# A change to a kernel

A Trainium2 kernel in raw Bass. Each change is traced through the code before it is run; then its result is given, and at the end why.

## The inputs

The reference program's inputs, by name, type and shape:

~~~text
L0_attn_hidden_states: float32 [16, 512, 256]
L0_attn_qkv_w: float32 [768, 256]
L0_attn_q_norm_w: float32 [256]
L0_attn_k_norm_w: float32 [256]
L0_attn_lr_proj_w: float32 [12, 256]
L0_attn_lr_proj_b: float32 [12]
L0_attn_w0: float32 [4, 128, 64]
L0_attn_w1: float32 [4, 64, 128]
L0_attn_w2: float32 [4, 128, 64]
L0_ffn_centroids: float32 [16, 256]
L0_ffn_expert_biases: float32 [16]
L0_ffn_Wr: float32 [16, 256, 256]
L0_ffn_br: float32 [16, 256]
L0_ffn_Ws: float32 [2, 256, 256]
L0_ffn_bs: float32 [2, 256]
L1_attn_gamma: float32 [256]
L1_attn_w_qkv: float32 [256, 3072]
L1_attn_w_out: float32 [1024, 256]
L1_ffn_weight: float32 [256, 256]
L1_ffn_alpha: float32 [1]
L1_ffn_bias: float32 [256]
~~~

## The kernel

This version passes the check below. Parts that the changes do not touch are left out, as marked.

~~~python
from contextlib import ExitStack
import concourse.bass as bass
from concourse import mybir
F32 = mybir.dt.float32
F32R = mybir.dt.float32r
ALU = mybir.AluOpType
ACT = mybir.ActivationFunctionType
AX = mybir.AxisListType
P = 128
D = 256
KD = D // P
NE = 16
NS = 2
FH, FD, FM = 4, 64, 128
H, DH = 16, 64
S = 512
TB = S // P
HP = H // 2
U = 2
GU = TB // U
TOP = 2
class Step:
    def __init__(self, reg, scale, const):
        self.reg, self.scale, self.const = reg, scale, const
    def __add__(self, d):
        return Step(self.reg, self.scale, self.const + d)
    def slot(self, ring):
        assert self.reg is None or self.scale % ring == 0
        return self.const % ring
    def within(self, lo, hi):
        return True if self.reg is not None else lo <= self.const < hi
    def times(self, per, k=0):
        base = per * self.const + k
        return base if self.reg is None else self.reg * (self.scale * per) + base
def after(eng, sem, per, step, k):
    value = step.times(per, k)
    if step.reg is not None:
        assert step.scale * per + per * step.const + k > 0
        eng.wait_ge(sem, value)
    elif value > 0:
        eng.wait_ge(sem, value)
class Early:
    def __init__(self, nc, ctx):
        self.halves = [ctx.enter_context(nc.sbuf_tensor(f"w_{p}", [P, KD * NE * D], F32R)) for p in ("hi", "lo")]
        n, m = KD * 3 * H * DH, HP * D
        assert n + m == KD * NE * D
        self.wqkv = [w[:, 0:n].rearrange("p (k n) -> p k n", k=KD) for w in self.halves]
        self.wout = [w[:, n:n + m].rearrange("p (q n) -> p q n", q=HP) for w in self.halves]
        self.xT = [ctx.enter_context(nc.sbuf_tensor(f"xT_{p}", [P, KD, S], F32R)) for p in ("hi", "lo")]
        self.outs = ctx.enter_context(nc.sbuf_tensor("outs", [P, 2, S], F32))
        self.gamma1 = ctx.enter_context(nc.sbuf_tensor("gamma1", [P, KD], F32))
        self.xt_in, self.gamma_in, self.xh_act, self.xl_dve = [
            ctx.enter_context(nc.semaphore(n)) for n in ("xt_in", "gamma_in", "xh_act", "xl_dve")]
class Kept:
    def __init__(self, nc, ctx, tiles, jobs):
        def sb(name, shape, dt=F32):
            return ctx.enter_context(nc.sbuf_tensor(name, shape, dt))
        self.place = sb("place", [P, TOP, tiles], mybir.dt.uint32)
        self.place_f = sb("place_f", [P, TOP, tiles])
        self.step = sb("step", [P, NE])
        self.share = [sb(f"share{k}", [P, tiles]) for k in range(TOP)]
        self.ident = sb("ident_f", [P, P])
        self.ident_r = sb("ident_r", [P, P], F32R)
        self.wtern = sb("wtern", [P, KD, D])
        self.alpha_bc = sb("alpha_bc", [P, 1])
        self.table = sb("table", [1, 2 * 2 * P], mybir.dt.uint32)
class Ahead:
    RING = 6
    def __init__(self, nc, ctx, io, part):
        self.acc = ctx.enter_context(nc.sbuf_tensor("acc_s", [P, self.RING, U, D], F32))
        self.x = ctx.enter_context(nc.sbuf_tensor("x_s", [P, self.RING, U, D], F32))
        self.a_in = [ctx.enter_context(nc.semaphore(f"a_in{i}_s")) for i in range(self.RING)]
        self.part = part
        self.x_dram = io["x"].rearrange("(u t p) d -> u p t d", t=U, p=P)
    def load(self, sp, u):
        g, half = u // GU, u % GU * U * P
        sp.dma_start(self.acc[:, u % self.RING], self.part[g * GU:(g + 1) * GU].rearrange("m p a b -> p m (a b)")[:, :, half:half + U * P]
                     ).then_inc(self.a_in[u % self.RING], 16)
        sp.dma_start(self.x[:, u % self.RING], self.x_dram[u]).then_inc(self.a_in[u % self.RING], 16)
class Second:
    def __init__(self, nc, ctx, io, early):
        self.raw = ctx.enter_context(nc.sbuf_tensor("w_raw", [P, 2 * NE * D], F32))
        self.w_in = [ctx.enter_context(nc.semaphore(f"w_in{i}")) for i in range(2)]
# ... lines 84 to 94 left out
    def load(self, sp, i):
        at, source = self.sources[i]
        to = self.raw[:, at] if i < KD else self.raw[:, at].rearrange("p (q n) -> p q n", n=D)
        sp.dma_start(to, source).then_inc(self.w_in[min(i, KD) // KD], 16)
def need(eng, sem, per, n, k):
    if per * n + k > 0 and n >= 0:
        eng.wait_ge(sem, per * n + k)
def route(nc, io, rows, part, region, jobs, kept, ahead, wr, raw, bias_bc):
    x_dram = io["x"].rearrange("(g t p) d -> g p t d", t=TB, p=P)
    GN = x_dram.shape[0]
    NU = GN * GU
    XR, XN, XT, RW = 3, 5, 8, 2
    spare = rows.shape[0] - NE * region
    with ExitStack() as ctx:
        def sb(name, shape, dt=F32):
            return ctx.enter_context(nc.sbuf_tensor(f"{name}_a", shape, dt))
        def sem(name):
            return ctx.enter_context(nc.semaphore(f"{name}_a"))
        def bank(name, n=1):
            return ctx.enter_context(nc.psum_tensor(f"{name}_a", [P, n, 512], F32))
# ... lines 115 to 128 left out
        before = sb("before", [P, P], F32R)
        behind = sb("behind", [P, P], F32R)
        every = sb("every", [P, P], F32R)
# ... lines 132 to 143 left out
        mv = sb("mv", [P, 2, TB, 2])
        rstd = sb("rstd", [P, 2, 3, TB])
        xt = sb("xt", [P, XT, U, KD, P])
        qw = sb("qw", [P, 3, U, D])
# ... lines 148 to 154 left out
        score = sb("score", [P, 2, TB, NE])
        expo = sb("expo", [P, 2, TB, NE])
        prob = sb("prob", [P, 2, TB, NE])
        work = sb("work", [P, 2, TB, NE])
        one = sb("one", [P, 2, TOP, TB, NE])
        mask = sb("mask", [P, 2, TB, NE], F32R)
        small = sb("small", [P, 2, 5, TB])
        spot = sb("spot", [P, 2, TB, NE])
# ... lines 163 to 171 left out
        psB = bank("psB")
        psC = bank("psC")
        small_in = [sem(f"small_in{i}") for i in range(7)]
        raw_in = [sem(f"raw_in{i}") for i in range(RW)]
        x_in = [sem(f"x_in{i}") for i in range(XR)]
        stored = [sem(f"stored{i}") for i in range(2)]
        sent = [sem(f"sent{i}") for i in range(XN)]
        (const_in, const_pool, const_dve, w1_act, wr_act, wr_dve, tern_dve, tern_pe, ln_dve, ln_pool, ln_act, t_pe,
         t_act, r_pe, r_act, r_dve, z_pool, zs_dve, zq_dve, q_pe, q_act, g_pe, g_act, g_dve, b_pe, b_act,
         rt_dve, rt_act, c_pe, tb_dve, ends_in) = map(sem, (
             "const_in", "const_pool", "const_dve", "w1_act", "wr_act", "wr_dve", "tern_dve", "tern_pe", "ln_dve", "ln_pool",
             "ln_act", "t_pe", "t_act", "r_pe", "r_act", "r_dve", "z_pool", "zs_dve", "zq_dve", "q_pe", "q_act",
             "g_pe", "g_act", "g_dve", "b_pe", "b_act", "rt_dve", "rt_act", "c_pe", "tb_dve",
             "ends_in"))
        IN_Q, IN_0, IN_2, IN_1, IN_S, IN_B, IN_T = range(7)
        ROUTE = 19
        POOL_CONST = 4 + 3 + 1 + 2 + 3 + 4 - 1
        def in_tiles(ap, n):
            return ap.unsqueeze(1).to_broadcast([P, n, ap.shape[-1]])
        def halves(ap):
            return ap.rearrange("(k p) n -> p k n", p=P)
        def weights_of_experts(c):
            return slice(None), c // 8, slice(c % 8 * NE * D // 8, (c % 8 + 1) * NE * D // 8)
# ... lines 195 to 197 left out
        def _(sp):
            def load_x(g):
                if g < GN:
                    need(sp, ln_act, TB, g - XR, TB)
                    sp.dma_start(x[:, g % XR], x_dram[g]).then_inc(x_in[g % XR], 16)
# ... lines 203 to 221 left out
            for v in steps:
# ... lines 223 to 226 left out
                if v == NU - 1:
                    sp.wait_ge(tb_dve, 1)
                    for h in range(2):
                        at = nc.values_load_multi_w_load_instructions(
                            ends_u[0:1, h * 8:(h + 1) * 8], engines=[mybir.EngineType.SP], min_val=0, max_val=NE * region - P,
                            skip_runtime_bounds_check_because="an end is a region's base and a count of at most N rows", bass_reorder=False)[1]
                        for e in range(8):
                            sp.dma_start(rows[bass.ds(at[e], P), :], zeros[:]).then_inc(ends_in, 16)
# ... lines 235 to 249 left out
            for r in range(XN):
                sp.wait_ge(sent[r], 16 * TOP * TB * len(range(r, GN, XN)))
            sp.wait_ge(ends_in, 16 * (NE + spare // P + 2 + 1))
            for r in range(2):
                sp.wait_ge(stored[r], 16 * (NU // 2))
        @block.gpsimd
        def _(g):
            own = [0]
            def const(ins):
                ins.then_inc(const_pool, 1)
                own[0] += 1
# ... lines 261 to 280 left out
            def scatter(v, which):
                q, first = (v - 1) // 2, TB * ((v - 1) % 2)
                if 0 <= q < GN:
                    need(g, rt_dve, ROUTE, q, ROUTE)
                    for i in which:
                        t, k = (first + i) // TOP, (first + i) % TOP
                        n = q * TB + t
                        g.indirect_dma_start(out=rows[:, :], out_offset=bass.IndirectOffsetOnAxis(
                            ap=kept.place[:, k, n:n + 1], axis=0), in_=xn[:, q % XN, t], in_offset=None).then_inc(sent[q % XN], 16)
            for v in steps:
                f2 = v + 2
                if 0 <= f2 < NU:
# ... lines 293 to 297 left out
                    g.tensor_tensor(roots[:, f2 % 4].rearrange("p a b -> p (a b)"), sums[:, f2 % 4].rearrange("p a b -> p (a b)"),
                                    power[:, 1, 0:U * (FH + 1)], ALU.pow).then_inc(z_pool, 1)
                if v % 2 == 1 and 0 <= (v + 5) // 2 < GN:
                    a = (v + 5) // 2
                    need(g, ln_dve, 9, a, 8)
                    need(g, ln_act, TB, a - 2, TB)
                    g.tensor_tensor(rstd[:, a % 2, 0], mv[:, a % 2, :, 1], eps[:, 0:TB], ALU.add).then_inc(ln_pool, 1)
                    need(g, ln_pool, 2, a, 1)
                    g.tensor_tensor(rstd[:, a % 2, 1], rstd[:, a % 2, 0], power[:, 0, 0:TB], ALU.pow).then_inc(ln_pool, 1)
                scatter(v, range(4))
        @block.scalar
        def _(a):
            def rest_of_weights():
                a.wait_ge(small_in[IN_1], 16)
                a.activation(w1[:], raw_1[:], ACT.Copy, scale=0.5).then_inc(w1_act, 1)
            def hidden_tanh(u, p):
                c = 2 * u + p
                need(a, g_pe, 1, c, 1)
                need(a, b_pe, KD, u // GU - 2, p + 1)
                a.activation(th[:, c % 8], psG[:, :, 0:U * P], ACT.Tanh, scale=0.5).then_inc(g_act, 1)
            for v in steps:
                f1, f3, f4 = v + 1, v + 3, v + 4
                if 0 <= v < NU:
                    hidden_tanh(v, 0)
                if 0 <= f4 < NU:
                    need(a, t_pe, 1, f4, 1)
                    need(a, b_pe, KD, (f4 - XT) // GU, KD)
                    a.activation(xt[:, f4 % XT].rearrange("p a b c -> p (a b c)"), psT[:, 0], ACT.Copy).then_inc(t_act, 1)
                u = v - 2
                if 0 <= u < NU:
                    need(a, b_pe, 1, u, 1)
                    if u >= 2:
                        a.wait_ge(stored[u % 2], 16 * (u // 2))
                    if u == 0:
                        a.wait_ge(tern_dve, 6)
                    a.activation(acc[:, u % 2].rearrange("p a b -> p (a b)"), psB[:, 0], ACT.Identity,
                                 bias=mean_b[:, u % KD:u % KD + 1]).then_inc(b_act, 1)
                if 0 <= f3 < NU:
                    need(a, r_pe, 1, f3, 1)
                    need(a, z_pool, 2, f3 - 4, 2)
                    need(a, r_act, 3, f3 - 2, 2)
                    for t in range(U):
                        a.activation(junk[:, f3 % 2, t], psR[:, t, 0:D], ACT.Square, scale=float(D) ** -0.5,
                                     accum_out=sums[:, f3 % 4, t, FH:FH + 1]).then_inc(r_act, 1)
                if 0 <= v < NU:
                    hidden_tanh(v, 1)
                if 0 <= f3 < NU:
                    need(a, r_dve, 2, f3, 1)
                    need(a, zs_dve, 1, f3 - 2, 1)
                    a.activation(z2[:, f3 % 2], qw[:, f3 % 3], ACT.Square).then_inc(r_act, 1)
                if 0 <= f1 < NU:
                    need(a, q_pe, 1, f1, 1)
                    need(a, g_pe, 2, f1 - 2, 2)
                    a.activation(qt[:, f1 % 2].rearrange("p a b c -> p (a b c)"), psQ[:, 0], ACT.Copy).then_inc(q_act, 1)
                if v % 2 == 1 and 0 <= (v + 5) // 2 < GN:
                    g = (v + 5) // 2
                    need(a, ln_dve, 9, g, 9)
                    if g >= XN:
                        a.wait_ge(sent[g % XN], 16 * TOP * TB * (g // XN))
                        need(a, t_pe, 1, GU * (g - XN) + GU - 1, 1)
                    for t in range(TB):
                        a.activation(xn[:, g % XN, t], x[:, g % XR, t], ACT.Identity, bias=rstd[:, g % 2, 2, t:t + 1],
                                     scale=rstd[:, g % 2, 1, t:t + 1]).then_inc(ln_act, 1)
                q = (v + 2) // 2
                if v % 2 == 0 and 0 <= q < GN:
                    need(a, rt_dve, ROUTE, q, 2)
                    a.activation(expo[:, q % 2], expo[:, q % 2], ACT.Exp).then_inc(rt_act, 1)
                if v == -5:
                    rest_of_weights()
                c = v - 2
                if 0 <= c < 16:
                    a.wait_ge(raw_in[c % RW], 16 * (c // RW + 1))
                    a.activation(wr[0][weights_of_experts(c)], raw[:, c % RW], ACT.Copy).then_inc(wr_act, 1)
        @block.vector
        def _(v_):
            v = v_
            own = [0]
            def chain(ins):
                ins.then_inc(tern_dve, 1)
                own[0] += 1
                v.wait_ge(tern_dve, own[0])
            def rest_of_weights():
                v.wait_ge(small_in[IN_S], 32)
                chain(v.tensor_tensor(wshare[:], raw_s[:, :, 0], raw_s[:, :, 1], ALU.add))
                chain(v.tensor_scalar(wshare[:], wshare[:], 1.0 / NS, None, ALU.mult))
                for k in range(KD):
                    chain(v.tensor_tensor(wshare[:, k, k * P:(k + 1) * P], wshare[:, k, k * P:(k + 1) * P], kept.ident[:], ALU.add))
                v.wait_ge(small_in[IN_B], 16 * NS * KD)
                chain(v.tensor_tensor(mean_b[:], raw_b[:, :, 0], raw_b[:, :, 1], ALU.add))
                chain(v.tensor_scalar(mean_b[:], mean_b[:], 1.0 / NS, None, ALU.mult))
            def ternary_delta():
                v.wait_ge(small_in[IN_T], 16)
                chain(v.tensor_reduce(delta[:, 0:1], raw_t[:].rearrange("p k n -> p (k n)"), AX.X, ALU.add, apply_absolute_value=True))
            def ternary():
                v.wait_ge(tern_pe, 1)
                chain(v.tensor_scalar(delta[:, 1:2], psB[:, 0, 0:1], 1.0 / (D * D), 0.7, ALU.mult, ALU.mult))
                chain(v.tensor_scalar(delta[:, 2:3], delta[:, 1:2], -1.0, None, ALU.mult))
                chain(v.tensor_scalar(tern[:, 0], raw_t[:], delta[:, 1:2], None, ALU.is_gt))
                chain(v.tensor_scalar(tern[:, 1], raw_t[:], delta[:, 2:3], None, ALU.is_lt))
                chain(v.tensor_tensor(kept.wtern[:], tern[:, 0], tern[:, 1], ALU.subtract))
            def hidden_product(u, p):
                c = 2 * u + p
                need(v, g_act, 1, c, 1)
                v.scalar_tensor_tensor(out=th[:, c % 8], in0=th[:, c % 8], scalar=1.0, in1=psG[:, :, 0:U * P],
                                       op0=ALU.add, op1=ALU.mult).then_inc(g_dve, 1)
                need(v, g_dve, 2, c, 1)
                v.tensor_tensor(th[:, c % 8], th[:, c % 8], psG[:, :, U * P:2 * U * P], ALU.mult).then_inc(g_dve, 1)
            def route_op(q, k, ins):
                ins.then_inc(rt_dve, 1)
                need(v, rt_dve, ROUTE, q, k)
            def over_tiles(ap):
                return ap.unsqueeze(2).to_broadcast([P, TB, NE])
            def highest(q):
                s, r = small[:, q % 2], q % 2
                need(v, r_dve, 1, GU * q + GU - 1, 1)
                route_op(q, 1, v.tensor_reduce(s[:, 0], score[:, r], AX.X, ALU.max))
                route_op(q, 2, v.tensor_tensor(expo[:, r], score[:, r], over_tiles(s[:, 0]), ALU.subtract))
            def choose(q):
                s, r = small[:, q % 2], q % 2
                here = slice(q * TB, (q + 1) * TB)
                need(v, rt_act, 1, q, 1)
                route_op(q, 3, v.tensor_reduce(s[:, 1], expo[:, r], AX.X, ALU.add))
                route_op(q, 4, v.reciprocal(kept.share[0][:, here], s[:, 1]))
                route_op(q, 5, v.tensor_tensor(prob[:, r], expo[:, r], over_tiles(kept.share[0][:, here]), ALU.mult))
                route_op(q, 6, v.scalar_tensor_tensor(out=work[:, r], in0=expo[:, r], scalar=1.0, in1=in_tiles(rank_up[:], TB),
                                                      op0=ALU.is_ge, op1=ALU.mult))
                route_op(q, 7, v.tensor_reduce(s[:, 3], work[:, r], AX.X, ALU.max))
                need(v, c_pe, 2, q - 2, 2)
                route_op(q, 8, v.tensor_tensor(one[:, r, 0], in_tiles(rank_up[:], TB), over_tiles(s[:, 3]), ALU.is_equal))
            def choose_second(q):
                s, r = small[:, q % 2], q % 2
                here = slice(q * TB, (q + 1) * TB)
                route_op(q, 9, v.scalar_tensor_tensor(out=prob[:, r], in0=one[:, r, 0], scalar=-2.0, in1=prob[:, r],
                                                      op0=ALU.mult, op1=ALU.add))
                route_op(q, 10, v.tensor_reduce(kept.share[1][:, here], prob[:, r], AX.X, ALU.max))
                route_op(q, 11, v.tensor_tensor(work[:, r], prob[:, r], over_tiles(kept.share[1][:, here]), ALU.is_ge))
                route_op(q, 12, v.tensor_tensor(work[:, r], work[:, r], in_tiles(rank_up[:], TB), ALU.mult))
                route_op(q, 13, v.tensor_reduce(s[:, 4], work[:, r], AX.X, ALU.max))
                route_op(q, 14, v.tensor_tensor(one[:, r, 1], in_tiles(rank_up[:], TB), over_tiles(s[:, 4]), ALU.is_equal))
                route_op(q, 15, v.tensor_tensor(mask[:, r], one[:, r, 0], one[:, r, 1], ALU.add))
            def settle_places(q):
                r, here = q % 2, slice(q * TB, (q + 1) * TB)
                need(v, c_pe, 2, q, 1)
                route_op(q, 16, v.tensor_tensor(spot[:, r], psC[:, 0, 0:TB * NE].rearrange("p (t e) -> p t e", t=TB),
                                                in_tiles(ebase[:], TB), ALU.add))
                route_op(q, 17, v.tensor_tensor(one[:, r], one[:, r], spot[:, r].unsqueeze(1).to_broadcast([P, TOP, TB, NE]), ALU.mult))
                route_op(q, 18, v.tensor_reduce(kept.place_f[:, :, here], one[:, r], AX.X, ALU.add))
                route_op(q, 19, v.tensor_copy(kept.place[:, :, here], kept.place_f[:, :, here]))
            last = [0]
            def tables(ins):
                ins.then_inc(tb_dve, 1)
                last[0] += 1
                v.wait_ge(tb_dve, last[0])
            def make_tables():
                need(v, c_pe, 2, GN - 1, 2)
                tables(v.tensor_tensor(ends_u[:], psC[:, 0, 0:NE], ebase[:], ALU.add))
                tables(v.tensor_scalar(counts_i[:, 0:NE], psC[:, 0, 0:NE], float(P - 1), None, ALU.add))
                tables(v.tensor_scalar(counts_i[:, NE:2 * NE], counts_i[:, 0:NE], P.bit_length() - 1, None, ALU.arith_shift_right))
                tables(v.tensor_copy(tiles_f[:, 0], counts_i[:, NE:2 * NE]))
# ... lines 457 to 472 left out
            def weights_low(c):
                if 0 <= c < 16:
                    at = weights_of_experts(c)
                    v.wait_ge(wr_act, c + 1)
                    v.tensor_tensor(wr[1][at], raw[:, c % RW], wr[0][at].bitcast(F32), ALU.subtract).then_inc(wr_dve, 1)
            for s in steps:
                f1, f3, f4 = s + 1, s + 3, s + 4
                weights_low(s - 3)
                if s == NU - 1:
                    make_tables()
                if 0 <= s < NU:
                    hidden_product(s, 0)
                if 0 <= f1 < NU:
                    need(v, z_pool, 2, f1, 2)
                    root = roots[:, f1 % 4]
                    v.scalar_tensor_tensor(out=qs[:, f1 % 4, 0], in0=root[:, :, FH:FH + 1].to_broadcast([P, U, FH]),
                                           scalar=1e-5, in1=root[:, :, 0:FH], op0=ALU.mult, op1=ALU.add).then_inc(zq_dve, 1)
                    need(v, zq_dve, 3, f1, 1)
                    v.reciprocal(qs[:, f1 % 4, 1], qs[:, f1 % 4, 0]).then_inc(zq_dve, 1)
                    need(v, zq_dve, 3, f1, 2)
                    need(v, q_pe, 1, f1 - 2, 1)
                    v.tensor_tensor(qn[:, f1 % 2].rearrange("p t (h d) -> p (t h) d", h=FH),
                                    qw[:, f1 % 3].rearrange("p t (h d) -> p (t h) d", h=FH),
                                    qs[:, f1 % 4, 1].rearrange("p t h -> p (t h)").unsqueeze(2).to_broadcast([P, U * FH, FD]),
                                    ALU.mult).then_inc(zq_dve, 1)
                if 0 <= f3 < NU:
                    need(v, r_act, 3, f3, 2)
                    if f3 == 0:
                        v.wait_ge(const_in, 16 * 3)
                    at = f3 % GU * U
                    v.tensor_tensor(qw[:, f3 % 3], psR[:, :, 0:D], in_tiles(qw_bc[:], U), ALU.mult).then_inc(r_dve, 1)
                    v.tensor_tensor(score[:, f3 // GU % 2, at:at + U], psR[:, :, D:D + NE], in_tiles(ebias_bc[:], U),
                                    ALU.add).then_inc(r_dve, 1)
                if s % 2 == 1 and 0 <= (s + 1) // 2 < GN:
                    choose((s + 1) // 2)
                if s % 2 == 0 and 0 <= s // 2 < GN:
                    settle_places(s // 2)
                if 0 <= s < NU:
                    hidden_product(s, 1)
                if s % 2 == 1 and 0 <= (s + 5) // 2 < GN:
                    g = (s + 5) // 2
                    need(v, ln_pool, 2, g, 2)
                    v.scalar_tensor_tensor(out=rstd[:, g % 2, 2], in0=mv[:, g % 2, :, 0], scalar=-1.0, in1=rstd[:, g % 2, 1],
                                           op0=ALU.mult, op1=ALU.mult).then_inc(ln_dve, 1)
                if 0 <= f3 < NU:
                    need(v, r_act, 3, f3, 3)
                    v.tensor_reduce(sums[:, f3 % 4, :, 0:FH], z2[:, f3 % 2].rearrange("p t (h d) -> p t h d", h=FH), AX.X,
                                    ALU.add).then_inc(zs_dve, 1)
                if s % 2 == 0 and 0 <= (s + 6) // 2 < GN:
                    g = (s + 6) // 2
                    v.wait_ge(x_in[g % XR], 16 * (g // XR + 1))
                    for t in range(TB):
                        v.bn_stats(stats[:, g % 2, t], x[:, g % XR, t]).then_inc(ln_dve, 1)
                    need(v, ln_dve, 9, g, 4)
                    need(v, ln_pool, 2, g - 2, 1)
                    for t in range(TB):
                        v.bn_aggr(mv[:, g % 2, t], stats[:, g % 2, t]).then_inc(ln_dve, 1)
                q = (s + 2) // 2
                if s % 2 == 0 and 0 <= q < GN:
                    highest(q)
                if s % 2 == 1 and 0 <= (s + 1) // 2 < GN:
                    choose_second((s + 1) // 2)
                if s == -6:
                    v.wait_ge(const_pool, POOL_CONST)
                    for to, of in ((before[:], masks[:, 0]), (behind[:], masks[:, 1]), (every[:], masks[:, 2]),
                                   (kept.ident_r[:], kept.ident[:]), (rank_up[:], counts_i[:, 0:NE]),
                                   (ebase[:], counts_i[:, NE:2 * NE]), (jcol[:], counts_i[:, 2 * NE:2 * NE + 4])):
# ... lines 540 to 548 left out
        def _(pe):
            pe.wait_ge(const_pool, POOL_CONST)
            def hidden(u, p):
                c = 2 * u + p
                need(pe, q_act, 1, u, 1)
                need(pe, g_dve, 2, c - 1, 2)
                if u == 0:
                    pe.wait_ge(small_in[IN_0], 16)
                    pe.wait_ge(small_in[IN_2], 16)
                for w, at in ((w0, 0), (w2, U * P)):
                    for j in range(2):
                        rows_j = slice(j * FD, (j + 1) * FD)
                        mm = pe.matmul(psG[:, j, at:at + U * P], w[rows_j, p],
                                       qt[rows_j, u % 2, p].rearrange("p a b -> p (a b)"), start=True, stop=True)
                mm.then_inc(g_pe, 1)
            for v in steps:
                f1, f3, f4 = v + 1, v + 3, v + 4
                if 0 <= v < NU:
                    hidden(v, 0)
                if v % 2 == 0 and 0 <= v // 2 < GN:
                    q = v // 2
                    need(pe, rt_dve, ROUTE, q, 15)
                    picked = mask[:, q % 2].rearrange("p t e -> p (t e)")
                    pe.matmul(psC[:, 0, 0:TB * NE], before[:], picked, start=(q == 0), stop=False, skip_group_check=True)
                    for d in range(1, TB):
                        mm = pe.matmul(psC[:, 0, d * NE:TB * NE], every[:], picked[:, 0:(TB - d) * NE], start=False,
                                       stop=(d == TB - 1), skip_group_check=True)
                    mm.then_inc(c_pe, 1)
                if 0 <= f4 < NU:
                    g = f4 // GU
                    at = f4 % GU * U
                    need(pe, ln_act, TB, g, at + U)
                    need(pe, t_act, 1, f4 - 1, 1)
                    for t in range(U):
                        for k in range(KD):
                            mm = pe.transpose(psT[:, 0, (t * KD + k) * P:(t * KD + k + 1) * P],
                                              xn[:, g % XN, at + t, k * P:(k + 1) * P], kept.ident[:])
                    mm.then_inc(t_pe, 1)
                if 0 <= f3 < NU:
                    if f3 == 0:
                        pe.wait_ge(small_in[IN_Q], 16)
                    need(pe, t_act, 1, f3, 1)
                    need(pe, r_act, 3, f3 - 1, 2)
                    need(pe, r_dve, 2, f3 - 1, 2)
                    for t in range(U):
                        for k in range(KD):
                            mm = pe.matmul(psR[:, t, 0:D + NE], xt[:, f3 % XT, t, k], wq[:, k], start=(k == 0), stop=(k == KD - 1))
                    mm.then_inc(r_pe, 1)
                if 0 <= v < NU:
                    hidden(v, 1)
                if 0 <= f1 < NU:
                    need(pe, zq_dve, 3, f1, 3)
                    need(pe, q_act, 1, f1 - 1, 1)
                    for p in range(FH // 2):
                        for t in range(U):
                            at = (p * U + t) * P
                            mm = pe.transpose(psQ[:, 0, at:at + P], qn[:, f1 % 2, t, p * P:(p + 1) * P], kept.ident[:])
                    mm.then_inc(q_pe, 1)
                if v % 2 == 0 and 0 <= v // 2 < GN:
                    q = v // 2
                    need(pe, rt_dve, ROUTE, q, 16)
                    picked = mask[:, q % 2].rearrange("p t e -> p (t e)")
                    pe.matmul(psC[:, 0, 0:TB * NE], behind[:], picked, start=False, stop=False, skip_group_check=True)
                    for d in range(1, TB):
                        mm = pe.matmul(psC[:, 0, 0:(TB - d) * NE], every[:], picked[:, d * NE:TB * NE], start=False,
                                       stop=(d == TB - 1), skip_group_check=True)
                    mm.then_inc(c_pe, 1)
                u = v - 1
                if 0 <= u < NU:
# ... lines 618 to 625 left out
                    for k in range(KD):
                        tokens = xt[:, (u - m) % XT:(u - m) % XT + GU, :, k].rearrange("p u t c -> p (u t) c")
                        pe.matmul(psB[:, 0], wshare[:, k, rows_m], tokens, start=(k == 0), stop=False, skip_group_check=True)
                    first = (2 * (u - m) + m) % 8
                    for j in range(2):
                        mm = pe.matmul(psB[j * FD:(j + 1) * FD, 0], w1[:, 2 * m + j], th[:, first:first + 3:2, j], start=False, stop=True,
                                       skip_group_check=True)
                    mm.then_inc(b_pe, 1)
                if v == -1:
                    pe.wait_ge(tern_dve, 7)
                    pe.matmul(psB[:, 0, 0:1], masks[:, 2], delta[:, 0:1], start=True, stop=True).then_inc(tern_pe, 1)
def experts(nc, io, rows, results, region, jobs, kept, ahead, second, wr, bias_bc):
    with ExitStack() as ctx:
        def sb(name, shape, dt=F32):
            return ctx.enter_context(nc.sbuf_tensor(f"{name}_e", shape, dt))
        def sem(name):
            return ctx.enter_context(nc.semaphore(f"{name}_e"))
        def bank(name, n=1):
            return ctx.enter_context(nc.psum_tensor(f"{name}_e", [P, n, 512], F32))
        XS = 12
# ... lines 646 to 656 left out
        PAIRS = jobs // U
        def flat(ap):
            return ap.rearrange("p a b c -> p (a b c)")
        block = ctx.enter_context(nc.Block())
        GROUP = 8
        class Offsets:
            def __init__(self, engine, first, most):
                self.engine, self.first, self.most, self.held = engine, first, most, {}
            def load(self, g):
                n = min(GROUP, jobs - g * GROUP)
                if n > 0 and g not in self.held:
                    at = self.first + g * GROUP
                    self.held[g] = nc.values_load_multi_w_load_instructions(
                        kept.table[0:1, at:at + n], engines=[self.engine], min_val=0, max_val=self.most,
                        skip_runtime_bounds_check_because="the tables are made from counts and clamped on the chip", bass_reorder=False)[1]
            def ahead(self, j):
                if j % GROUP == 0:
                    self.load(j // GROUP)
                    self.load(j // GROUP + 1)
            def __getitem__(self, j):
                return self.held[j // GROUP][j % GROUP]
# ... lines 678 to 681 left out
            def load(j):
                if j < jobs:
                    source.ahead(j)
                    need(sp, t_pe, 1, (j - XS) // U, 1)
                    sp.dma_start(xs[:, j % XS].bitcast(F32), rows[bass.ds(source[j], P), :]).then_inc(x_in[j % XS], 16)
# ... lines 687 to 700 left out
        def _(g):
            g.tensor_copy(moved[:], kept.place_f[:]).then_inc(place_pool, 1)
            for e in range(1, NE):
                g.tensor_scalar(shift[:], kept.place_f[:], float(e * region), kept.step[:, e - 1:e], ALU.is_ge,
                                ALU.mult).then_inc(place_pool, 1)
                g.wait_ge(place_pool, 2 * e)
                g.tensor_tensor(moved[:], moved[:], shift[:], ALU.add).then_inc(place_pool, 1)
                g.wait_ge(place_pool, 2 * e + 1)
            g.tensor_copy(kept.place[:], moved[:])
        @block.scalar
        def _(a):
            for n in range(PAIRS):
                need(a, t_pe, 1, n, 1)
                need(a, y_pe, 1, n - 2, 1)
                a.activation(flat(xt[0][:, n % 2]), psT[:, n % 2], ACT.Copy).then_inc(t_act, 1)
# ... lines 716 to 733 left out
        def _(pe):
            def turn(n):
                if n < PAIRS:
                    for t in range(U):
                        j = n * U + t
                        need(pe, x_in[j % XS], 16, j // XS, 16)
                    need(pe, t_dve, 1, n - 2, 1)
                    for t in range(U):
                        j = n * U + t
                        for k in range(KD):
                            at = (t * KD + k) * P
                            mm = pe.transpose(psT[:, n % 2, at:at + P].bitcast(F32R), xs[:, j % XS, k * P:(k + 1) * P], kept.ident_r[:])
                    mm.then_inc(t_pe, 1)
# ... lines 747 to 749 left out
            for n in range(PAIRS):
# ... lines 751 to 754 left out
                for t in range(U):
# ... lines 756 to 758 left out
                    for k in range(KD):
                        left = [part[:, n % 2, t, k] for part in xt]
                        right = [part[:, k, bass.ds(at, D)] for part in wr]
                        pe.matmul(out, left[0], right[0], start=(k == 0), stop=False)
                        pe.matmul(out, left[0], right[1], start=False, stop=False)
                        mm = pe.matmul(out, left[1], right[0], start=False, stop=(k == KD - 1))
                mm.then_inc(y_pe, 1)
def settle(nc, io, results, part, xT_dram, base_dram, early, kept, ahead, second, room):
    NU = part.shape[0]
    NW, W = NU // 2, 2 * U
    AR, YR, XR = ahead.RING, 6, 6
    LEAST = 1e-12 * float(D) ** -0.5
    with ExitStack() as ctx:
        def sb(name, shape, dt=F32):
            return ctx.enter_context(nc.sbuf_tensor(f"{name}_s", shape, dt))
        def sem(name):
            return ctx.enter_context(nc.semaphore(f"{name}_s"))
        def bank(name, n=1):
            return ctx.enter_context(nc.psum_tensor(f"{name}_s", [P, n, 512], F32))
# ... lines 778 to 782 left out
        mv = sb("mv", [P, 2, W, 2])
# ... lines 784 to 798 left out
        SD, FC = 4 + 2 + 2, 9
        SCALE, SHIFT, GAIN = 3, 4, 5
        def flat(ap):
            return ap.rearrange("p a b c -> p (a b c)")
        def factor(u, i, t):
            c = u % 2 * U + t
            return fac[:, u // 2 % 2, i, c:c + 1]
# ... lines 806 to 808 left out
            def load(u):
                if u < NU:
                    need(sp, s_dve, SD, u - AR, 4)
                    ahead.load(sp, u)
            def base_rows(u):
                if u >= 0:
                    b, t = u // GU, u % GU * U
                    need(sp, o_dve, U, u, U)
                    sp.dma_start(base_dram[b, :, t:t + U, :], base[:, u % 2]).then_inc(based[u % 2], 16)
# ... lines 818 to 840 left out
        def _(g):
            def gather(u):
                need(g, s_dve, SD, u - YR, 4)
                for t in range(U):
                    n = u * U + t
                    for k in range(TOP):
                        g.indirect_dma_start(out=y[:, u % YR, t, k], out_offset=None, in_=results[:, :],
                                             in_offset=bass.IndirectOffsetOnAxis(ap=kept.place[:, k, n:n + 1], axis=0)
                                             ).then_inc(y_in[u % YR], 16)
            for u in range(NU):
                gather(u)
        def pieces_of(w):
            return range(min(max(2 * (w - 2), 0), PIECES), min(max(2 * (w - 1), 0), PIECES))
        PIECES = len(second.pieces)
        ROWS_AT = 12
        @block.scalar
        def _(a):
            def split_high(i):
                source, (hi, lo), k = second.pieces[i]
                if k is None:
                    a.wait_ge(second.w_in[1], 16)
                    a.activation(hi, source, ACT.Copy).then_inc(w_act, 1)
                else:
                    a.wait_ge(second.w_in[0], 16 * KD)
                    a.wait_ge(gamma_dve, 1)
                    a.activation(hi, source, ACT.Copy, scale=early.gamma1[:, k:k + 1]).then_inc(w_act, 1)
# ... lines 867 to 892 left out
        def _(v):
# ... lines 894 to 899 left out
            def split_low(i):
                source, (hi, lo), k = second.pieces[i]
                v.wait_ge(w_act, i + 1)
                if k is None:
                    v.tensor_tensor(lo, source, hi.bitcast(F32), ALU.subtract).then_inc(w_dve, 1)
                else:
                    v.scalar_tensor_tensor(out=lo, in0=source, scalar=early.gamma1[:, k:k + 1], in1=hi.bitcast(F32), op0=ALU.mult,
                                           op1=ALU.subtract).then_inc(w_dve, 1)
            def finish(u):
                if 0 <= u < NU:
                    need(v, f_pe, 1, u, 1)
                    if u >= 2:
                        v.wait_ge(based[u % 2], 16 * (u // 2))
                    for t in range(U):
                        v.scalar_tensor_tensor(out=base[:, u % 2, t], in0=psF[:, u % 2, t * D:(t + 1) * D], scalar=factor(u, GAIN, t),
                                               in1=x1[:, u % XR, t], op0=ALU.mult, op1=ALU.add).then_inc(o_dve, 1)
            def gathered(u):
# ... lines 917 to 936 left out
                for t in range(U):
                    v.bn_aggr(mv[:, u // 2 % 2, u % 2 * U + t], stats[:, u % 2, t]).then_inc(s_dve, 1)
            def variances(w):
                need(v, s_dve, SD, 2 * w + 1, SD)
                need(v, s_act, 1, w - 2, 1)
                v.tensor_tensor(vs[:, w % 2], mv[:, w % 2, :, 1].unsqueeze(1).to_broadcast([P, 2, W]), eps[:], ALU.add).then_inc(v_dve, 1)
            def factors(w):
                f, (inverse, other, s) = fac[:, w % 2], [newton[:, i] for i in range(3)]
# ... lines 945 to 980 left out
            def parts(u):
                if u < NU:
                    pe.wait_ge(a_in[u % AR], 32 * (u // AR + 1))
                    need(pe, s_dve, SD, u - 4, 2)
                    for t in range(U):
                        pe.matmul(psA[:, u % 4, t * D:(t + 1) * D], kept.ident[:], x[:, u % AR, t], start=True, stop=False,
                                  skip_group_check=True)
                        for m in range(KD):
                            at = (t * KD + m) * P
                            mm = pe.matmul(psA[:, u % 4, at:at + P], acc[:, u % AR, m, t * P:(t + 1) * P], kept.ident[:], start=False,
                                           stop=True, skip_group_check=True)
                    mm.then_inc(p_pe, 1)
            def turn(u):
                need(pe, x_act, U, u, U)
                need(pe, t_act, 1, u - 2, 1)
                for t in range(U):
                    for k in range(KD):
                        at = (t * KD + k) * P
                        mm = pe.transpose(psT[:, u % 2, at:at + P], xr[:, u % 2, t, k * P:(k + 1) * P], kept.ident[:])
                mm.then_inc(t_pe, 1)
            def product(u):
                need(pe, t_act, 1, u, 1)
                need(pe, o_dve, U, u - 2, U)
                for t in range(U):
                    for k in range(KD):
                        out = psF[:, u % 2, t * D:(t + 1) * D]
                        mm = pe.matmul(out, xrt[:, u % 2, t, k], kept.wtern[:, k], start=(k == 0), stop=(k == KD - 1))
                mm.then_inc(f_pe, 1)
# ... lines 1009 to 1017 left out
def phase_b(nc, io, xT_dram, base_dram, early):
    B = base_dram.shape[0]
    NH = B * H
    NP = B * HP
    out_dram = io["out"].rearrange("(b t p) d -> b t p d", t=TB, p=P)
    with ExitStack() as ctx:
        def sb(name, shape, dt=F32):
            return ctx.enter_context(nc.sbuf_tensor(f"{name}_b", shape, dt))
        def sem(name):
            return ctx.enter_context(nc.semaphore(f"{name}_b"))
        inverse_dram = nc.dram_tensor("inverse_dram", [2, 2, S], F32, kind="Internal").ap()
        def bank(name, n=1):
            return ctx.enter_context(nc.psum_tensor(f"{name}_b", [P, n, 512], F32))
# ... lines 1031 to 1065 left out
        READY = 5
        def flat(ap):
            return ap.rearrange("p a b -> p (a b)")
        def value_slots(part, t, half):
            return vals[part][:, t, half * HP:(half + 1) * HP, 0:DH]
        def value_heads(ap):
            return ap.rearrange("p (h d) -> p h d", h=HP)
        UNITS = {0: ("V", 0, 3), 1: ("O", -1, 2), 2: ("O", -1, 3), 3: ("V", 0, 4), 4: ("V", 0, 5),
# ... lines 1074 to 1076 left out
        def batch(g, d=0):
            return Step(g.reg, 1, g.const // H + d)
        def pair_at(g, d):
            return Step(g.reg, HP, (g.const + d) // 2)
        def unit(g):
            kind, d, number = UNITS[g.const % H]
            b = batch(g, d)
            return (kind, b, number) if b.within(0, B) else None
        def former(g):
            for d in range(1, H):
                if unit(g + -d) is not None:
                    return unit(g + -d)
            return None
        def k_unit(g):
            p = pair_at(g, 3)
            return p if g.const % 2 == 1 and p.within(0, NP) else None
        def q_unit(g):
            p = pair_at(g, 2)
            return p if g.const % 2 == 0 and p.within(0, NP) else None
        block = ctx.enter_context(nc.Block())
        def for_steps(eng, step):
            for g in range(-3, H):
                step(Step(None, H, g))
            if B > 2:
                with eng.Fori(1, B - 1) as it:
                    for h in range(H):
                        step(Step(it, H, h))
            for g in range(H * (B - 1), NH + 11):
                step(Step(None, H, g))
        @block.sync
        def _(sp):
            def load_x(b):
                sp.dma_start(raw_x.bitcast(F32), xT_dram[b.times(1)]).then_inc(xt_in, 16)
            def load_base(b, t):
                after(sp, out_st[t], 16, b + -1, 16)
                sp.dma_start(acc[:, t], base_dram[b.times(1), :, t, :]).then_inc(base_in[t], 16)
            def spread_sums(g):
                m = g + -1
                if m.within(0, NH):
                    j, pair = m.const % 2, pair_at(m, 0)
                    row, r = (1 - j) * DH, pair.slot(2)
                    after(sp, nm_act, 4, pair, 2 * j + 1)
                    sp.dma_start(spread[:, r, j], inverse[row:row + 1, r].rearrange("a (p t) -> a p t", p=P)[0:1])\
                        .then_inc(spread_in[j], 16)
# ... lines 1121 to 1147 left out
                def last_unit(g):
                    kind, b, number = unit(g) or ("", None, 0)
                    return (b, number - TB) if kind == "O" and number >= TB else (None, None)
# ... lines 1151 to 1174 left out
                def low(c):
                    if c == 0:
                        after(pool, ph_act, 1, g, 1)
                    else:
                        after(pool, ph_dve, 1, g, 1)
                    pool.tensor_tensor(pp[1][:, c], pf[:, c], pp[0][:, c].bitcast(F32), ALU.subtract).then_inc(pl_pool, 1)
# ... lines 1181 to 1197 left out
        def _(a):
            def rows_high(b, source):
                after(a, xt_in, 16, b, 16)
                a.activation(xT[0][:], source.bitcast(F32), ACT.Copy).then_inc(xh_act, 1)
            def step(g):
                def exp(c):
                    after(a, st_pe, 2, g, c + 1)
                    after(a, pl_pool, 2, g + -1, c + 1)
                    a.activation(pf[:, c], psS[:], ACT.Exp).then_inc(exp_act, 1)
                def high():
                    after(a, exp_act, 2, g, 1)
                    after(a, pv_pe, 2, g + -1, 1)
                    a.activation(pp[0][:, 0], pf[:, 0], ACT.Copy).then_inc(ph_act, 1)
                def values_high():
                    if unit(g) is not None and unit(g)[0] == "V":
                        kind, b, number = unit(g)
                        half, t = number // TB, number % TB
                        after(a, v_pe, 8, b, number + 1)
                        after(a, pv_pe, 2, Step(b.reg, H, (b.const - 1) * H + half * 8 + 7), 2)
                        if number == 0 and b.reg is None and b.const == 0:
                            a.wait_ge(ready, READY)
                        a.activation(value_slots(0, t, half), value_heads(psY[:, 0]), ACT.Copy).then_inc(v_act, 1)
                here, p = g.within(0, NH), q_unit(g)
                def part(dst, j, scale):
                    a.activation(dst[0:DH, 2 * p.slot(2) + j], psX[j * DH:(j + 1) * DH, 0], ACT.Copy,
                                 scale=scale).then_inc(kq_act, 1)
# ... lines 1224 to 1261 left out
        def _(v):
            v.memset(kB[DH:DH + TB].bitcast(F32), 1.0).then_inc(const_dve, 1)
            def rows_low(b, source, k):
                after(v, xh_act, 1, b, 1)
                v.tensor_tensor(xT[1][:, k], source[:, k].bitcast(F32), xT[0][:, k].bitcast(F32), ALU.subtract).then_inc(xl_dve, 1)
            def step(g):
                p = q_unit(g)
                def low(dst, hi, j, k, scale):
                    slot = 2 * p.slot(2) + j
                    after(v, kq_act, 4, p, k)
                    v.scalar_tensor_tensor(out=dst(slot), in0=psX[j * DH:(j + 1) * DH, 0], scalar=scale,
                                           in1=hi[0:DH, slot].bitcast(F32), op0=ALU.mult,
                                           op1=ALU.subtract).then_inc(kq_dve, 1)
# ... lines 1275 to 1278 left out
                def maximum(c):
                    after(v, sn_pe, 2, n, c + 1)
                    v.tensor_reduce(negmax[:, n.slot(2), 2 * c:2 * c + 2], psN[:], AX.X, ALU.max,
                                    negate=True).then_inc(mx_dve, 1)
                if n.within(0, NH):
                    maximum(0)
# ... lines 1285 to 1299 left out
                def row():
                    if n.within(0, NH):
                        after(v, mt_pe, 1, n, 1)
                        v.tensor_tensor(qB[DH:DH + TB, n.slot(4)].rearrange("r (t p) -> r t p", t=TB),
                                        psN[0:TB, 0, 0:P].unsqueeze(1).to_broadcast([TB, TB, P]),
                                        own_tile[:].unsqueeze(2).to_broadcast([TB, TB, P]), ALU.mult).then_inc(mr_dve, 1)
                def q_low(j):
                    if p is not None:
                        low(lambda slot: qA[DH:2 * DH, slot], qA, j, j + 3, DH ** -0.5)
# ... lines 1309 to 1340 left out
        def _(pe):
            def three(out, left, right, start, stop):
                (lh, ll), (rh, rl) = left, right
                pe.matmul(out, lh, rh, start=start, stop=False)
                pe.matmul(out, lh, rl, start=False, stop=False)
                return pe.matmul(out, ll, rh, start=False, stop=stop)
            pe.wait_ge(ready, READY)
            pe.wait_ge(const_dve, 1)
            def values(part, h, t):
                return vals[part][:, t, h]
# ... lines 1351 to 1427 left out
            def step(g):
# ... lines 1429 to 1448 left out
                if n.within(0, NH):
                    if n.reg is None and n.const == 0:
                        pe.wait_ge(const_dve, 2)
                    after(pe, mx_dve, 2, n, 2)
                    pe.matmul(psN[0:TB, 0, 0:P], negmax[:, n.slot(2)], ident[:], start=True, stop=True).then_inc(mt_pe, 1)
                if g.const % 2 == 0:
                    shared(g)
# ... lines 1456 to 1458 left out
def two_layers(nc, **io):
    N = io["x"].shape[0]
    B = N // S
# ... lines 1462 to 1464 left out
    rows = nc.dram_tensor("rows_dram", [NE * region + spare * P, D], F32, kind="Internal").ap()
    results = nc.dram_tensor("results_dram", [jobs * P, D], F32, kind="Internal").ap()
    part = nc.dram_tensor("part_dram", [N // P // U, P, U, D], F32, kind="Internal").ap()
    xT = nc.dram_tensor("xT_dram", [B, P, KD, S], F32, kind="Internal").ap()
    base = nc.dram_tensor("base_dram", [B, P, TB, D], F32, kind="Internal").ap()
    with ExitStack() as ctx:
        early = Early(nc, ctx)
        with ExitStack() as first:
# ... lines 1473 to 1475 left out
            bias_bc = first.enter_context(nc.sbuf_tensor("bias_bc", [P, NE * D], F32))
# ... lines 1477 to 1503 left out
def kernel(**inputs):
# ... lines 1505 to 1510 left out
    for name, value in lay_out(inputs).items():
        value = np.ascontiguousarray(value)
        arrays[f"{name}_dram"] = value
        io[name] = nc.dram_tensor(f"{name}_dram", value.shape, mybir.dt.from_np(value.dtype), kind="ExternalInput").ap()
    io["out"] = nc.dram_tensor("out_dram", (shape[0] * shape[1], D), F32, kind="ExternalOutput").ap()
# ... lines 1516 to 1519 left out
~~~

## The check

Each version is built for the chip and then run in the instruction-level simulator with its race detector on. The run must end, and the outputs must be finite and agree with the reference within bounds. A version can fail by a data race, a semaphore race, a deadlock, NaN or inf, wrong values, a read of memory that it has not written, or a refusal by the build. The simulator fills memory that was never written with NaN and refuses most reads of bytes that still belong to an earlier tile.

## Change 1, to the kernel above

~~~diff
--- before.py
+++ after.py
@@ -323,6 +323,10 @@
                     need(a, t_pe, 1, f4, 1)
                     need(a, b_pe, KD, (f4 - XT) // GU, KD)
                     a.activation(xt[:, f4 % XT].rearrange("p a b c -> p (a b c)"), psT[:, 0], ACT.Copy).then_inc(t_act, 1)
+                q = (v + 1) // 2
+                if v % 2 == 1 and 0 <= q < GN:
+                    need(a, rt_dve, ROUTE, q, 2)
+                    a.activation(expo[:, q % 2], expo[:, q % 2], ACT.Exp).then_inc(rt_act, 1)
                 u = v - 2
                 if 0 <= u < NU:
                     need(a, b_pe, 1, u, 1)
@@ -358,10 +362,6 @@
                     for t in range(TB):
                         a.activation(xn[:, g % XN, t], x[:, g % XR, t], ACT.Identity, bias=rstd[:, g % 2, 2, t:t + 1],
                                      scale=rstd[:, g % 2, 1, t:t + 1]).then_inc(ln_act, 1)
-                q = (v + 2) // 2
-                if v % 2 == 0 and 0 <= q < GN:
-                    need(a, rt_dve, ROUTE, q, 2)
-                    a.activation(expo[:, q % 2], expo[:, q % 2], ACT.Exp).then_inc(rt_act, 1)
                 if v == -5:
                     rest_of_weights()
                 c = v - 2
@@ -496,24 +496,24 @@
                                     qs[:, f1 % 4, 1].rearrange("p t h -> p (t h)").unsqueeze(2).to_broadcast([P, U * FH, FD]),
                                     ALU.mult).then_inc(zq_dve, 1)
                 if 0 <= f3 < NU:
-                    need(v, r_act, 3, f3, 2)
+                    need(v, r_pe, 1, f3, 1)
                     if f3 == 0:
                         v.wait_ge(const_in, 16 * 3)
                     at = f3 % GU * U
                     v.tensor_tensor(qw[:, f3 % 3], psR[:, :, 0:D], in_tiles(qw_bc[:], U), ALU.mult).then_inc(r_dve, 1)
                     v.tensor_tensor(score[:, f3 // GU % 2, at:at + U], psR[:, :, D:D + NE], in_tiles(ebias_bc[:], U),
                                     ALU.add).then_inc(r_dve, 1)
+                if s % 2 == 1 and 0 <= (s + 5) // 2 < GN:
+                    g = (s + 5) // 2
+                    need(v, ln_pool, 2, g, 2)
+                    v.scalar_tensor_tensor(out=rstd[:, g % 2, 2], in0=mv[:, g % 2, :, 0], scalar=-1.0, in1=rstd[:, g % 2, 1],
+                                           op0=ALU.mult, op1=ALU.mult).then_inc(ln_dve, 1)
                 if s % 2 == 1 and 0 <= (s + 1) // 2 < GN:
                     choose((s + 1) // 2)
                 if s % 2 == 0 and 0 <= s // 2 < GN:
                     settle_places(s // 2)
                 if 0 <= s < NU:
                     hidden_product(s, 1)
-                if s % 2 == 1 and 0 <= (s + 5) // 2 < GN:
-                    g = (s + 5) // 2
-                    need(v, ln_pool, 2, g, 2)
-                    v.scalar_tensor_tensor(out=rstd[:, g % 2, 2], in0=mv[:, g % 2, :, 0], scalar=-1.0, in1=rstd[:, g % 2, 1],
-                                           op0=ALU.mult, op1=ALU.mult).then_inc(ln_dve, 1)
                 if 0 <= f3 < NU:
                     need(v, r_act, 3, f3, 3)
                     v.tensor_reduce(sums[:, f3 % 4, :, 0:FH], z2[:, f3 % 2].rearrange("p t (h d) -> p t h d", h=FH), AX.X,
@@ -565,15 +565,6 @@
                 f1, f3, f4 = v + 1, v + 3, v + 4
                 if 0 <= v < NU:
                     hidden(v, 0)
-                if v % 2 == 0 and 0 <= v // 2 < GN:
-                    q = v // 2
-                    need(pe, rt_dve, ROUTE, q, 15)
-                    picked = mask[:, q % 2].rearrange("p t e -> p (t e)")
-                    pe.matmul(psC[:, 0, 0:TB * NE], before[:], picked, start=(q == 0), stop=False, skip_group_check=True)
-                    for d in range(1, TB):
-                        mm = pe.matmul(psC[:, 0, d * NE:TB * NE], every[:], picked[:, 0:(TB - d) * NE], start=False,
-                                       stop=(d == TB - 1), skip_group_check=True)
-                    mm.then_inc(c_pe, 1)
                 if 0 <= f4 < NU:
                     g = f4 // GU
                     at = f4 % GU * U
@@ -594,6 +585,15 @@
                         for k in range(KD):
                             mm = pe.matmul(psR[:, t, 0:D + NE], xt[:, f3 % XT, t, k], wq[:, k], start=(k == 0), stop=(k == KD - 1))
                     mm.then_inc(r_pe, 1)
+                if v % 2 == 0 and 0 <= v // 2 < GN:
+                    q = v // 2
+                    need(pe, rt_dve, ROUTE, q, 15)
+                    picked = mask[:, q % 2].rearrange("p t e -> p (t e)")
+                    pe.matmul(psC[:, 0, 0:TB * NE], before[:], picked, start=(q == 0), stop=False, skip_group_check=True)
+                    for d in range(1, TB):
+                        mm = pe.matmul(psC[:, 0, d * NE:TB * NE], every[:], picked[:, 0:(TB - d) * NE], start=False,
+                                       stop=(d == TB - 1), skip_group_check=True)
+                    mm.then_inc(c_pe, 1)
                 if 0 <= v < NU:
                     hidden(v, 1)
                 if 0 <= f1 < NU:
~~~

### Trace

1. Hunks in order.
 - ACT: the `Exp` on `expo[:, q % 2]` moves from the end of even v (q = (v+2)//2) to odd v (q = (v+1)//2), after the `xt` copy. It touches `rt_dve` and `rt_act`.
 - ACT: the old block is removed.
 - DVE: the wait before the `qw` and `score` writes changes from `r_act` (3·f3+2) to `r_pe` (f3+1). It touches psR's two banks.
 - DVE: the `rstd[:, g % 2, 2]` instruction moves ahead of `choose`, `settle_places` and `hidden_product(s, 1)`. It touches `ln_pool` and `ln_dve`.
 - PE: the first psC group moves from before the psT transposes to after the psR matmuls. It touches `rt_dve` and `c_pe`.

2. Does the moved Exp still meet its producer and consumer? `highest(q)` runs at s = 2q-2 and brings `rt_dve` to 19q+2. Exp now runs at v = 2q-1. For q=0, v=-1 waits for 2. For q=1, v=1 waits for 21. For q=GN-1, v=NU-3. `choose(q)` runs at s = 2q-1 and waits for `rt_act` q+1. The q range is unchanged, so the count is complete.

3. Can ACT block there in a cycle? Exp at v=1 needs DVE to finish step 0. DVE step 0 needs `g_act` 2, `r_act` for f3=3 (12) and `z_pool`, all fed by ACT instructions of step 0 or earlier. PE's psB work in step 0 precedes ACT's `b_act` of step 1. No wait in DVE step 0 needs ACT step 1, so no cycle forms. The old `expo` contents of q-2 have only DVE readers, and the DVE rewrite waits on its own chain of `rt_dve`; closed.

4. The DVE wait: which orders did `need(v, r_act, 3, f3, 2)` carry? Data in psR comes from PE, `mm.then_inc(r_pe, 1)`, and the new wait covers that: at s=-3, f3=0 it waits for `r_pe` 1, at s=0 for 4, and at f3=NU-1 for NU.
 For `qw[:, f3 % 3]`, the previous tenant is f3-3. Its ACT reader is the third `r_act` of f3-3. DVE waited one step earlier for `need(v, r_act, 3, f3, 3)` of f3-1, which is later than that. Its DVE reader `qn` is covered by `need(v, zq_dve, 3, f1, 2)` with f1 = f3-2. Both close.

5. Does the lost wait order anything in psR itself? ACT runs, for each t, `a.activation(junk[:, f3 % 2, t], psR[:, t, 0:D], ACT.Square, ...)`, after `need(a, r_pe, 1, f3, 1)`. DVE runs `v.tensor_tensor(qw[:, f3 % 3], psR[:, :, 0:D], ...)` and then reads `psR[:, :, D:D + NE]`, now after the same `r_pe` value. At f3=0, ACT and DVE are both released by `r_pe` = 1, and neither waits for the other before its psR reads. ACT's wait on `r_dve` comes only afterwards, before `z2`. ACT's other waits are `z_pool` of f3-4 and `r_act` of f3-2, neither of which includes this DVE read.
 Each `psR[:, t]` is 512 fp32, one 2 KiB bank, on all 128 partitions. Both engines read banks t=0 and t=1 over all four quadrants. The Trainium skill's PSUM page counts ScalarE-read with VectorE-read on one bank and quadrant as a collision, same bytes or not, with wrong data to the readers. The old wait for `r_act` 3·f3+2 was exactly the point where both Squares had finished. The pair is now unordered for every f3.

6. Is PE's rewrite of psR still safe? It waits for `r_act` (f3-1, 2) and `r_dve` (f3-1, 2), so both readers end first. The fault is confined to the two readers.

7. The `rstd` move: `ln_dve` per g remains 4 stats, 4 aggregates, then this one as the ninth. The eight come at even s-1 and the ninth at odd s. For g=3 this is s=0, then s=1. The instruction waits for `ln_pool` 2g+2, and Pool makes it at v=s after `ln_dve` 9g+8, already posted. Pool's earlier `z_pool` in that step uses f2=s+2, whose `zs_dve` came in DVE step s-1; the waits on lines 293 to 297 are not printed. The overwrite of `rstd[:, g % 2, 2]` follows Pool's `need(g, ln_act, TB, a - 2, TB)`. ACT's need for `ln_dve` 9g+9 is met sooner; closed.

8. The psC move: at v=2q PE waits for `rt_dve` 19q+15, posted by `choose_second(q)` at s=2q-1. Between old and new place, PE issues only psT and psR work. DVE in step 2q passes its psR reads after `r_pe`, then `settle_places` waits for `c_pe` 2q+1, which PE posts before `hidden(v, 1)` and without needing that step's later DVE work. PE then waits for 19q+16 at the second group, as DVE supplies. The start flag remains on q=0's `before` matmul, and group order is kept. `make_tables` at s=NU-1 follows `c_pe` 2·GN from v=NU-2. No cycle.

9. Weighing: the reorders hold. The changed wait leaves ACT's Squares and DVE's `qw`/`score` reads of the same psR banks unordered from f3=0 onwards. A PSUM bank conflict is the forecast first failure. The remaining doubt is whether the detector reports read against read, since the data values alone would be right in a model without collisions.

Verdict before the run: it fails with a data race (chance of passing: 27 in 100).

### Result

The version failed with a data race.

~~~text
PsumBankConflict: PSUM bank conflict (core 0): DVE READ(psR_a) and the earlier Activation READ(psR_a) both use PSUM bank 2, partitions 0-31, and nothing orders them: the earlier instruction is Activation instruction #8 and engine DVE is only synchronized with Activation instructions through #6.
Prior Instruction I-1021 : ACT Activation wait:S[r_pe_a]>=1 out=[dt.float32@acc_s_set:[[3072, 128], [1, 256]], dt.float32@sums_a_set+4:[[40, 128], [1, 1]]] in=[dt.float32@psR_a_set:[[1024, 128], [1, 256]], 0, 0.0625, 0] func=ActivationFunctionType.Square  update:S[r_act_a]++1
Current Instruction I-1935 : DVE TensorTensor wait:S[const_in_a]>=48 out=[dt.float32@qw_a_set:[[1536, 128], [1, 512]]] in=[dt.float32@psR_a_set:[[1024, 128], [512, 2], [1, 256]], dt.float32@qw_bc_a_set:[[256, 128], [0, 2], [1, 256]]] op=AluOpType.mult  update:S[r_dve_a]++1
~~~

## Trying a fix

Step 5 found this fault. The Activation I-1021 is the `Square` of f3=0, t=0, released by `r_pe_a` 1; I-1935 is DVE's `qw` product, also reading `psR_a`. DVE is synchronized with Activation only through #6, not #8, because the changed wait omits `r_act`.

~~~diff
--- before.py
+++ after.py
@@ -497,5 +497,5 @@
                                     ALU.mult).then_inc(zq_dve, 1)
                 if 0 <= f3 < NU:
-                    need(v, r_pe, 1, f3, 1)
+                    need(v, r_act, 3, f3, 2)
                     if f3 == 0:
                         v.wait_ge(const_in, 16 * 3)
~~~

Waiting for `r_act` 3·f3+2 puts both Squares before the `qw` and `score` reads, and through ACT's `r_pe` wait also orders the matmuls before them. The risk is a cycle with the moved Exp, which now precedes the Squares: it needs only `highest(q)` of the preceding DVE step, and PE's psR work now precedes its first psC group. The `rstd` and psC moves keep their counts, so a second hidden fault looks unlikely. Chance of passing: 90 in 100.

The patched version passed the check.

The run confirms that the restored wait orders DVE's psR reads after both Squares, for `qw` and `score` alike; the patched version was not run on a chip. It cures the fault. It gives up the changed wait and the overlap of DVE's reads with the Squares, which was the fault itself. The moved Exp, `rstd` and psC blocks stay and pass together; no run tested any of them alone.

## Why change 1 failed

The deciding rule is in the Trainium skill's PSUM page: two engines may not access one bank and quadrant together, reads included. It was measured on trn2 with ScalarE-read against VectorE-read: `PSUM_COLLISION`, status 1004, mostly wrong data. Before the change, `need(v, r_act, 3, f3, 2)` kept the two readers apart.

On a chip, harm comes when the reads overlap; that overlap was not run here.

The trace in hindsight. Step 5 decided it, with the right pair, the right first f3 and the right rule. The result settles step 9's doubt: the detector does report read against read.

One detail in step 3 is false: "PE's psB work in step 0 precedes ACT's b_act of step 1". PE uses u = v-1 and ACT u = v-2, so the psB group of u=0 comes at v=1 and ACT first posts `b_act` at v=2; neither exists in the steps named. The conclusion of no cycle does not depend on it.

Step 7 rests in part on the waits of Pool's root computation, which are in left-out lines. The patched version keeps the moved Exp, `rstd` and psC blocks and passes, which supports the conclusions of steps 2, 3, 7 and 8 in the simulator.

To carry over. When a wait on another reader's semaphore is replaced by a wait on the producer's, check whether the old count also kept two engines' reads of one PSUM bank and quadrant apart; correct data does not make those reads safe.
